# A change to a kernel

A Trainium2 kernel in Tile for eight cores. Each change is traced through the code before it is run; then its result is given, and at the end why.

## The inputs

From the reference program:

~~~python
kernel_name = 'mk_macaron_d1_jaxref_r8_813a41'
~~~

The reference program's inputs, by name, type and shape, before any split over the cores:

~~~text
L0_attn_x: bfloat16 [16, 512, 128]
L0_attn_Wq: bfloat16 [128, 128]
L0_attn_bq: bfloat16 [128]
L0_attn_Wk: bfloat16 [128, 128]
L0_attn_bk: bfloat16 [128]
L0_attn_Wv: bfloat16 [128, 128]
L0_attn_bv: bfloat16 [128]
L0_attn_Wo: bfloat16 [128, 128]
L0_attn_bo: bfloat16 [128]
L0_attn_head_mask: bfloat16 [16]
L0_ffn_gate_w: bfloat16 [8, 128]
L0_ffn_w_gate: bfloat16 [8, 128, 176]
L0_ffn_w_up: bfloat16 [8, 128, 176]
L0_ffn_w_down: bfloat16 [8, 176, 128]
L0_ffn_sw_gate: bfloat16 [128, 352]
L0_ffn_sw_up: bfloat16 [128, 352]
L0_ffn_sw_down: bfloat16 [352, 128]
~~~

## The kernel

This version passes the check below.

~~~python
import concourse.bass as bass
import concourse.tile as tile
from concourse import mybir
from concourse.masks import make_identity
BF = mybir.dt.bfloat16
HF = mybir.dt.float16
F32 = mybir.dt.float32
ACT = mybir.ActivationFunctionType
OP = mybir.AluOpType
AX = mybir.AxisListType
ET = mybir.EngineType
NB = 2
T = 512
NT = 4
D = 128
E = 8
F = 176
NR = 11
NS = 3
SF = 352
NC = NR + NS
Q = 256
SCALE = 8 ** -0.5
KAPPA = 7.1
RC_MIN, RC_MAX = 1e-34, 1e28
CHUNKS = [NR, NR + 1, NR + 2] + list(range(NR))
def input_shard_spec():
    return {"L0_attn_x": (("core_a", "core_b", "hbm"), None, None)}
class K:
    pass
def run(gen):
    for _ in gen:
        pass
class Fill:
    def __init__(self, rate):
        self.rate, self.credit, self.now, self.chains = rate, 0.0, 0, []
        self.hurry = self.hold = self.tail = False
        self.late, self.last = [], []
    def flush(self):
        late, self.late, self.last = self.late + self.last, [], []
        for f in late:
            f()
    def add(self, gen, front=False, want=None):
        c = K()
        c.gen, c.last = gen, self.now if want is None else self.now - 9
        c.want = next(gen, None) if want is None else want
        if c.want is not None:
            self.chains.insert(0, c) if front else self.chains.append(c)
    def step(self):
        self.now += 1
        self.credit = min(self.credit + self.rate, max(2.0, self.rate))
        self.bank, self.pair = False, 0
        for light in (True, False):
            for c in list(self.chains):
                self.serve(c, light)
    def serve(self, c, light):
        while c.want is not None:
            flags, wait = c.want
            if self.hold and "d" in flags:
                return
            wait = min(wait, 1) if self.hurry and "h" not in flags else wait
            need = 2 * flags.count("p") + flags.count("h")
            if (light and need) or self.pair + need > 2 or self.now - c.last < wait:
                return
            if ("a" in flags and self.bank) or ("h" in flags and self.credit < 1.0):
                return
            self.bank = self.bank or "a" in flags
            self.pair += need
            self.credit -= "h" in flags
            c.last = self.now
            c.want = next(c.gen, None)
        self.chains.remove(c)
    def drain(self, between=lambda: None, more=lambda: False):
        self.hurry, self.credit = True, -self.rate
        while more() or any(c.want[1] == 0 for c in self.chains):
            self.step()
            between()
            self.flush()
        self.hurry = False
def load_weights(s):
    nc, tc, ins, cp = s.nc, s.tc, s.ins, s.const
    s.xin = [cp.tile([128, NT, D], BF, name=f"xin{b}") for b in range(NB)]
    def load_x(b):
        nc.sync.dma_start(out=s.xin[b][:], in_=ins["L0_attn_x"][b].rearrange("(p t) d -> p t d", t=NT))
    def load(eng, name, shape, src, dt=BF):
        t = cp.tile(shape, dt, name=name)
        eng.dma_start(out=t[:], in_=src)
        return t
    load_x(0)
    s.gw = load(nc.scalar, "gw", [E, D], ins["L0_ffn_gate_w"][:, :])
    s.swg = cp.tile([128, NS * 128], BF, name="swg")
    s.swu = cp.tile([128, NS * 128], BF, name="swu")
    s.swd = cp.tile([128, NS, D], BF, name="swd")
    nc.scalar.dma_start(out=s.swg[:, 0:SF], in_=ins["L0_ffn_sw_gate"][:, :])
    nc.sync.dma_start(out=s.swu[:, 0:SF], in_=ins["L0_ffn_sw_up"][:, :])
    s.wg = load(nc.scalar, "wg", [128, E, F], ins["L0_ffn_w_gate"].rearrange("e d f -> d e f"))
    s.wu = load(nc.sync, "wu", [128, E, F], ins["L0_ffn_w_up"].rearrange("e d f -> d e f"))
    s.raw = {n: load(nc.sync, "raw" + n, [128, 128], ins["L0_attn_" + n][:, :]) for n in ("Wk", "Wq", "Wv", "Wo")}
    s.wd = load(nc.sync, "wd", [128, NR, D], ins["L0_ffn_w_down"].rearrange("e (r j) d -> (e r) j d", j=NR))
    nc.sync.dma_start(out=s.swd[:, 0:2, :], in_=ins["L0_ffn_sw_down"][0:256, :].rearrange("(c p) d -> p c d", p=128))
    nc.sync.dma_start(out=s.swd[0:96, 2, :], in_=ins["L0_ffn_sw_down"][256:352, :])
    load_x(1)
    def col(name, n):
        return load(nc.sync, name + "_c", [n, 1], ins["L0_attn_" + name].rearrange("(p o) -> p o", o=1))
    s.bq_b, s.bk_b, s.bv_b = col("bq", 128), col("bk", 128), col("bv", 128)
    s.hm_b = col("head_mask", 16)
    s.bo_b = load(nc.sync, "bo_r", [1, 128], ins["L0_attn_bo"].rearrange("(o d) -> o d", o=1))
    s.identh = cp.tile([128, 128], HF, name="identh")
    make_identity(nc, s.identh[:])
    s.ident = cp.tile([128, 128], BF, name="ident")
    nc.vector.tensor_copy(s.ident[:], s.identh[:])
    s.mhalf = cp.tile([128, NT], F32, name="mhalf")
    nc.vector.memset(s.mhalf[:], -0.5)
    s.tb = cp.tile([128, E], F32, name="tb")
    for e in range(E):
        nc.vector.memset(s.tb[:, e:e + 1], -1e-5 * e)
    s.onesq = cp.tile([128, 128], BF, name="onesq")
    nc.vector.memset(s.onesq[:], 1.0)
    s.zero = cp.tile([128, T], BF, name="zero")
    nc.vector.memset(s.zero[:], 0.0)
    nc.vector.memset(s.swg[:, SF:], 0.0)
    nc.vector.memset(s.swu[:, SF:], 0.0)
    nc.vector.memset(s.swd[96:128, 2, :], 0.0)
    s.kc = [[cp.tile([128, T], HF, name=f"kc{b}_{i}") for i in range(2)] for b in range(NB)]
    s.qm = [[cp.tile([128, 4, T], HF, name=f"qm{b}_{g}") for g in range(4)] for b in range(NB)]
    s.base = cp.tile([128, T], HF, name="qbase")
    s.vp = [cp.tile([128, NT, 16, 32], HF, name=f"vp{b}") for b in range(NB)]
    nc.vector.memset(s.vp[0][:], 0.0)
    nc.vector.memset(s.vp[0][:, :, :, 8:9], 1.0)
    warm(s, 9)
    ps = s.acc([128, 512], BF, "wT_ps")
    nc.tensor.transpose(ps[:, 0:E], s.gw[:], s.ident[0:E, 0:E])
    s.gwT = cp.tile([128, E], BF, name="gwT")
    nc.vector.tensor_copy(s.gwT[:], ps[:, 0:E])
def warm(s, n, pool=None):
    if not n:
        return
    po = s.po.tile([128, T], F32, name="po") if pool is None else s.gu.tile([128, T], F32, name="gu")
    for _ in range(n):
        s.nc.tensor.matmul(po[:], s.onesq[:], s.zero[:], start=True, stop=True)
def clear_pads(s):
    nc, cp = s.nc, s.const
    s.own = cp.tile([128, 16], F32, name="own")
    nc.gpsimd.memset(s.own[:], 1.0)
    nc.gpsimd.affine_select(out=s.own[:], in_=s.own[:], pattern=[[-8, 16]], compare_op=OP.is_ge,
                            fill=0.0, base=0, channel_multiplier=1)
    nc.gpsimd.affine_select(out=s.own[:], in_=s.own[:], pattern=[[8, 16]], compare_op=OP.is_ge,
                            fill=0.0, base=7, channel_multiplier=-1)
    s.selh = cp.tile([16, 128], BF, name="selh")
    nc.gpsimd.memset(s.selh[:], 1.0)
    nc.gpsimd.affine_select(out=s.selh[:], in_=s.selh[:], pattern=[[1, 128]], compare_op=OP.is_ge,
                            fill=0.0, base=0, channel_multiplier=-8)
    nc.gpsimd.affine_select(out=s.selh[:], in_=s.selh[:], pattern=[[-1, 128]], compare_op=OP.is_ge,
                            fill=0.0, base=7, channel_multiplier=8)
    s.wsq = cp.tile([128, 2, 128], BF, name="wsq")
    for i, n in enumerate(("Wk", "Wq")):
        nc.gpsimd.tensor_tensor(s.wsq[:, i, :], s.raw[n][:], s.raw[n][:], OP.mult)
    for b in range(NB):
        for i in range(2):
            nc.gpsimd.memset(s.kc[b][i][64:128, :], 1.0)
    nc.gpsimd.memset(s.vp[1][:], 0.0)
    nc.gpsimd.memset(s.vp[1][:, :, :, 8:9], 1.0)
def attn_weights(s):
    nc, cp, raw = s.nc, s.const, s.raw
    ps = s.acc([128, 4, 128], BF, "wT_ps")
    for i, n in enumerate(("Wk", "Wq", "Wv", "Wo")):
        nc.tensor.transpose(ps[:, i, :], raw[n][:], s.ident[:])
    yield
    wall = cp.tile([128, 4, 128], BF, name="wall")
    nc.vector.tensor_copy(wall[:], ps[:])
    s.wT = {n: wall[:, i, :] for i, n in enumerate(("Wk", "Wq", "Wv", "Wo"))}
    yield
    pw = s.acc([128, 512], F32, "ws_ps")
    nc.tensor.matmul(pw[:, 0:256], s.onesq[:], s.wsq[:].rearrange("p a b -> p (a b)"), start=True, stop=True)
    yield
    w2 = cp.tile([128, 2], F32, name="w2")
    nc.vector.tensor_reduce(w2[:], pw[:, 0:256].rearrange("p (a b) -> p a b", a=2), AX.X, OP.add)
    pr = cp.tile([128, 1], F32, name="w2p")
    nc.vector.tensor_scalar(pr[:], w2[:, 0:1], w2[:, 1:2], None, OP.mult)
    sh = cp.tile([128, 1], F32, name="shf")
    nc.gpsimd.tensor_tensor(sh[:], pr[:], s.mhalf[:, 0:1], OP.pow)
    s.bias = {}
    for n, b in (("bk", s.bk_b), ("bq", s.bq_b)):
        s.bias[n] = cp.tile([128, 1], F32, name=n + "_f")
        nc.vector.tensor_copy(s.bias[n][:], b[:])
    yield
    shift = cp.tile([128, 1], F32, name="shift")
    nc.vector.tensor_scalar(shift[:], sh[:], pr[:], -KAPPA / 128 / SCALE, OP.mult, OP.mult)
    nc.vector.tensor_scalar(s.base[:], s.identh[:, 64:65].to_broadcast([128, T]), shift[:], None, OP.mult)
    for b in range(NB):
        for g in range(4):
            nc.sync.dma_start(out=s.qm[b][g][:], in_=s.base[:].unsqueeze(1).to_broadcast([128, 4, T]))
    s.bvr = cp.tile([128, 128], BF, name="bvr")
    nc.vector.tensor_copy(s.bvr[:], s.bv_b[:].to_broadcast([128, 128]))
    yield
def out_weights(s):
    nc, cp = s.nc, s.const
    yield "a", 2
    pm = s.acc([128, 512], F32, "wm_ps")
    nc.tensor.matmul(pm[:, 0:1], s.selh[:], s.hm_b[:], start=True, stop=True)
    hm = cp.tile([128, 1], F32, name="hm")
    nc.vector.tensor_copy(hm[:], pm[:, 0:1])
    s.woT = cp.tile([128, 128], BF, name="woT")
    nc.vector.tensor_scalar(s.woT[:], s.wT["Wo"], hm[:], None, OP.mult)
    yield "a", 2
    pb = s.acc([128, 512], F32, "wb_ps")
    nc.tensor.matmul(pb[:, 0:128], s.bvr[:], s.woT[:], start=True, stop=False)
    nc.tensor.matmul(pb[:, 0:128], s.onesq[0:1, :], s.bo_b[:], start=False, stop=True)
    s.bfin = cp.tile([128, 128], F32, name="bfin")
    nc.vector.tensor_copy(s.bfin[:], pb[:, 0:128])
def norm_pair(s, x, t0, xn):
    nc = s.nc
    st = s.work.tile([128, 2, 6], F32, name="ln_st")
    mv = s.work.tile([128, 2, 2], F32, name="ln_mv")
    rs = s.work.tile([128, 2], F32, name="ln_rs")
    for t in range(2):
        nc.vector.bn_stats(st[:, t, :], x[:, t0 + t, :])
    for t in range(2):
        nc.vector.bn_aggr(mv[:, t, :], st[:, t, :])
    nc.vector.tensor_scalar(rs[:], mv[:, :, 1], 1e-5, None, OP.add)
    p = nc.gpsimd.tensor_tensor(rs[:], rs[:], s.mhalf[:, 0:2], OP.pow)
    def apply():
        for t in range(2):
            nc.vector.tensor_scalar(xn[:, t0 + t, :], x[:, t0 + t, :], mv[:, t, 0:1], rs[:, t:t + 1],
                                    OP.subtract, OP.mult)
    return p, apply
def norm_pieces(s, x, xn):
    yield "l", 0
    _, apply = norm_pair(s, x, 0, xn)
    yield "l", 2
    apply()
def layernorm(s, x, nt):
    xn = s.work.tile([128, NT, D], HF, name="ln_xn")
    parts = [norm_pair(s, x, t0, xn) for t0 in range(0, nt, 2)]
    for _, apply in parts:
        apply()
    return xn, parts[-1][0]
def flip(s, xn, nt, out):
    nc = s.nc
    ps = s.acc([128, NT, 128], HF, "tr_ps")
    for t in range(nt):
        nc.tensor.transpose(ps[:, t, :], xn[:, t, :], s.identh[:])
    return lambda: nc.vector.tensor_copy(out, ps[:, 0:nt, :].rearrange("p a b -> p (a b)"))
def logits(s, xT, nt):
    nc = s.nc
    sh = [128, nt, E]
    def tl(name, shape, dt=F32):
        return s.work.tile([128, NT] + shape, dt, name=name)[:, 0:nt]
    pl = s.acc([128, NT, E], F32, "rt_ps")[:, 0:nt]
    for t in range(nt):
        nc.tensor.matmul(pl[:, t, :], xT[:, 128 * t:128 * t + 128], s.gwT[:], start=True, stop=True)
    def rest():
        lg = tl("rt_lg", [E])
        nc.vector.tensor_tensor(lg, pl, s.tb[:].unsqueeze(1).to_broadcast(sh), OP.add)
        top = tl("rt_top", [8])
        for t in range(nt):
            nc.vector.max(top[:, t, :], lg[:, t, :])
        dl = tl("rt_dl", [E])
        nc.vector.tensor_tensor(dl, lg, top[:, :, 0:1].to_broadcast(sh), OP.subtract)
        mk = tl("rt_mk", [E])
        nc.vector.tensor_tensor(mk, lg, top[:, :, 1:2].to_broadcast(sh), OP.is_ge)
        return dl, mk
    return rest
def combine(s, dl, mk, nt):
    nc = s.nc
    sh = [128, nt, E]
    def tl(name, shape, dt=F32):
        return s.work.tile([128, NT] + shape, dt, name=name)[:, 0:nt]
    ex = tl("rt_ex", [E])
    nc.scalar.activation(ex, dl, ACT.Exp)
    def rest():
        return _combine(s, ex, mk, nt, tl, sh)
    return rest
def _combine(s, ex, mk, nt, tl, sh):
    nc = s.nc
    em = tl("rt_em", [E])
    nc.vector.tensor_tensor(em, ex, mk, OP.mult)
    s12 = tl("rt_s12", [])
    nc.vector.tensor_reduce(s12, em, AX.X, OP.add)
    z = tl("rt_z", [])
    nc.vector.tensor_reduce(z, ex, AX.X, OP.add)
    dn = tl("rt_dn", [])
    nc.vector.scalar_tensor_tensor(dn, z, 1e-20, s12, OP.mult, OP.add)
    rc = tl("rt_rc", [])
    nc.vector.reciprocal(rc, dn)
    cw = tl("rt_cw", [E])
    nc.vector.scalar_tensor_tensor(cw, em, 2.5, rc.unsqueeze(2).to_broadcast(sh), OP.mult, OP.mult)
    cr = tl("rt_cr", [E, 16], HF)
    nc.gpsimd.tensor_copy(cr, cw.unsqueeze(3).to_broadcast([128, nt, E, 16]))
    return cr
def spread(s, cr, nt, pc):
    nc = s.nc
    for t in range(nt):
        nc.tensor.matmul(pc[:, 128 * t:128 * t + 128], cr[:, t].rearrange("p e r -> p (e r)"), s.identh[:],
                         start=True, stop=True)
    return pc
def gate_up(s, c, xT, pg, pu):
    nc = s.nc
    wgv = s.wg[:].rearrange("d e (r j) -> d j (e r)", j=NR)
    wuv = s.wu[:].rearrange("d e (r j) -> d j (e r)", j=NR)
    lg = wgv[:, c] if c < NR else s.swg[:, 128 * (c - NR):128 * (c - NR) + 128]
    lu = wuv[:, c] if c < NR else s.swu[:, 128 * (c - NR):128 * (c - NR) + 128]
    nc.tensor.matmul(pg, lg, xT, start=True, stop=True)
    nc.tensor.matmul(pu, lu, xT, start=True, stop=True)
def down(s, h, t, py):
    nc = s.nc
    for k, c in enumerate(CHUNKS):
        lw = s.wd[:, c, :] if c < NR else s.swd[:, c - NR, :]
        nc.tensor.matmul(py, h[:, c, 128 * t:128 * t + 128], lw, start=k == 0, stop=k == NC - 1)
def ffn_fill(s, x, out):
    nc, w = s.nc, s.work
    n = 256
    xn = w.tile([128, 2, D], HF, name="ln_xn2")
    yield from norm_pieces(s, x, xn)
    yield "a", 1
    xT = w.tile([128, n], HF, name="ffn_xT")
    s.fill.late.append(flip(s, xn, 2, xT[:]))
    yield "a", 1
    lg, cr = [], []
    rest = logits(s, xT, 2)
    s.fill.late.append(lambda: lg.extend(rest()))
    yield "l", 1
    weigh = combine(s, *lg, 2)
    s.fill.late.append(lambda: cr.append(weigh()))
    h = s.hid.tile([128, NC, n], HF, name="ffn_h")
    cb = None
    held = []
    for k, c in enumerate(CHUNKS):
        if k == 5:
            yield "a", 1
            cb = w.tile([128, n], HF, name="ffn_cb")
            pc = spread(s, cr[0], 2, s.acc([128, T], F32, "rc_ps"))
            s.fill.late.append(lambda: nc.vector.tensor_copy(cb[:], pc[:, 0:n]))
        yield "h", 0
        gu = s.gu.tile([128, 2, n], F32, name="gu")
        gate_up(s, c, xT[:], gu[:, 0], gu[:, 1])
        a = w.tile([128, n], HF, name="ffn_a", bufs=4)
        def rest(gu=gu, a=a):
            th = w.tile([128, n], HF, name="ffn_th", bufs=4)
            nc.scalar.activation(th[:], gu[:, 0], ACT.Tanh, scale=0.5)
            nc.vector.scalar_tensor_tensor(a[:], th[:], 1.0, gu[:, 0], OP.add, OP.mult)
        def last(c=c, gu=gu, a=a, cb=cb):
            nc.vector.tensor_tensor(h[:, c], a[:], gu[:, 1], OP.mult)
            if c < NR:
                held.append(c)
            if cb is not None:
                for c2 in held:
                    nc.gpsimd.tensor_tensor(h[:, c2], h[:, c2], cb[:, 0:n], OP.mult)
                held.clear()
        s.fill.late.append(rest)
        s.fill.last.append(last)
    for t in range(2):
        yield "hd", 3 - 2 * t
        both = t == 0 and s.fill.tail
        ts = range(2) if both else [t]
        py = s.po.tile([128, 2, D], F32, name="po") if both else s.gu.tile([128, 2, D], F32, name="gu")
        for t2 in ts:
            down(s, h, t2, py[:, t2, :])
        def last(ts=ts, py=py):
            for t2 in ts:
                nc.vector.scalar_tensor_tensor(out[:, t2, :], py[:, t2, :], 0.25, x[:, t2, :], OP.mult, OP.add)
        s.fill.late.append(last)
        if both:
            break
def ffn_head(s, x, nt, head):
    xn = s.work.tile([128, nt, D], HF, name="ffh_xn")
    yield from norm_pieces(s, x, xn)
    yield "a", 1
    xT = s.work.tile([128, T], HF, name="ffw_xT")
    s.fill.late.append(flip(s, xn, nt, xT[:, 0:128 * nt]))
    yield "a", 1
    rest = logits(s, xT[:, 0:128 * nt], nt)
    s.fill.late.append(lambda: head.extend((xT, *rest())))
def ffn_wide(s, x, out, nt, head=None):
    nc, w = s.nc, s.work
    n = 128 * nt
    per = T // n
    first = head is None
    if first:
        xn, p = layernorm(s, x, nt)
        with s.tc.issue_after(p.ins):
            clear_pads(s)
        xT = w.tile([128, T], HF, name="ffw_xT")[:, 0:n]
        flip(s, xn, nt, xT)()
        dl, mk = logits(s, xT, nt)()
    else:
        xT, dl, mk = head[0][:, 0:n], head[1], head[2]
    h = s.hid.tile([128, NC, n], HF, name=f"ffw_h{nt}", bufs=1)
    groups = [CHUNKS[i:i + per] for i in range(0, NC, per)]
    if per == 2:
        groups = [[11, 12], [13]] + [[2 * i, 2 * i + 1] for i in range(5)] + [[10]]
    ps = {}
    def mm(gi):
        g = groups[gi]
        m = len(g) * n
        if gi % 3 == 2:
            pg, pu = (s.gu.tile([128, T], F32, name="gu")[:, 0:m] for _ in range(2))
        else:
            pt = s.sp.tile([128, 2, T], F32, name="sp")
            pg, pu = pt[:, 0, 0:m], pt[:, 1, 0:m]
        for k, c in enumerate(g):
            gate_up(s, c, xT, pg[:, k * n:(k + 1) * n], pu[:, k * n:(k + 1) * n])
        ps[gi] = pg, pu
    for gi in range(3):
        mm(gi)
    if first:
        warm(s, 3)
    cr = cb = pc = None
    held, py, done = [], [], 0
    def add_down(gi):
        if not py:
            py.append(s.po.tile([128, nt, D], F32, name="po"))
            keep(True)
        for c in groups[gi]:
            lw = s.wd[:, c, :] if c < NR else s.swd[:, c - NR, :]
            for t in range(nt):
                nc.tensor.matmul(py[0][:, t, :], h[:, c, 128 * t:128 * t + 128], lw,
                                 start=False, stop=c == groups[-1][-1] and t == nt - 1)
    def keep(start=False):
        nc.tensor.matmul(py[0][:].rearrange("p t d -> p (t d)"), s.onesq[:], s.zero[:, 0:n], start=start, stop=False)
    if not first:
        yield
    for gi, g in enumerate(groups):
        m = len(g) * n
        pg, pu = ps.pop(gi)
        a = w.tile([128, T], HF, name="ffw_a", bufs=3)
        c0 = g[0]
        hv = h[:, c0:c0 + len(g), :]
        av, uv = (v.rearrange("p (k n) -> p k n", n=n) for v in (a[:, 0:m], pu))
        if not first and gi == 0:
            cr = combine(s, dl, mk, nt)()
        if first and gi == 0:
            th = w.tile([128, T], HF, name="ffw_th", bufs=3)
            nc.scalar.activation(th[:, 0:m], pg, ACT.Tanh, scale=0.5)
            nc.vector.scalar_tensor_tensor(a[:, 0:m], th[:, 0:m], 1.0, pg, OP.add, OP.mult)
            nc.vector.scalar_tensor_tensor(hv, av, 0.5, uv, OP.mult, OP.mult)
            cr = combine(s, dl, mk, nt)()
        else:
            nc.scalar.activation(a[:, 0:m], pg, ACT.Silu)
            if gi % 2 == 0:
                us = w.tile([128, T], HF, name="ffw_u", bufs=3)
                nc.scalar.copy(us[:, 0:m], pu)
                uv = us[:, 0:m].rearrange("p (k n) -> p k n", n=n)
            nc.vector.tensor_tensor(hv, av, uv, OP.mult)
        if gi == 3:
            pc = spread(s, cr, nt, s.po.tile([128, T], F32, name="po"))
        if gi == 4:
            cb = w.tile([128, T], HF, name="rt_cb")
            nc.scalar.copy(cb[:, 0:n], pc[:, 0:n])
        if gi + 3 < len(groups):
            mm(gi + 3)
        if cb is not None:
            while done <= gi - (3 if gi + 3 < len(groups) else 1):
                add_down(done)
                done += 1
        if not first and 0 < done:
            keep()
        if c0 < NR:
            held.append((gi, hv, len(g)))
        if cb is not None:
            for i, hv2, lg in held:
                eng = nc.vector if i % 3 == 1 or i > len(groups) - 5 else nc.gpsimd
                eng.tensor_tensor(hv2, hv2, cb[:, 0:n].unsqueeze(1).to_broadcast([128, lg, n]), OP.mult)
            held = []
        yield
    for gi in range(done, len(groups)):
        add_down(gi)
    if first:
        warm(s, 14, s.gu)
    for t in range(nt):
        nc.vector.scalar_tensor_tensor(out[:, t, :], py[0][:, t, :], 0.5, x[:, t, :], OP.mult, OP.add)
        yield
def residual(s, b, x):
    s.nc.gpsimd.tensor_tensor(s.xb[b][:], x, s.bfin[:].unsqueeze(1).to_broadcast([128, NT, D]), OP.add)
def values(s, b, half, xT):
    nc = s.nc
    pv = s.acc([128, 2, 128], F32, "v_ps")
    for t in range(2):
        nc.tensor.matmul(pv[:, t, :], xT[:, 128 * t:128 * t + 128], s.wT["Wv"], start=True, stop=True)
    s.fill.late.append(lambda: nc.vector.tensor_copy(s.vp[b][:, 2 * half:2 * half + 2, :, 0:8],
                                                     pv[:].rearrange("p t (h d) -> p t h d", d=8)))
def scatter(s, b, k, q, cols, first=False):
    nc = s.nc
    for i in range(first, 2):
        nc.sync.dma_start(out=s.kc[b][i][0:64, cols], in_=k[64 * i:64 * i + 64, :])
    for h in range(4 * first, 16):
        r = 8 * (h % 8)
        nc.sync.dma_start(out=s.qm[b][h // 4][r:r + 8, h % 4, cols], in_=q[8 * h:8 * h + 8, :])
def qkv_first(s, xn, busy):
    nc = s.nc
    xT, q, k = (s.work.tile([128, T], HF, name=n, bufs=1) for n in ("at_xT", "at_q", "at_k"))
    cols = [slice(0, Q), slice(Q, T)]
    def project(half):
        c = cols[half]
        gu = s.gu.tile([128, 2, Q], F32, name="gu")
        for i, n in enumerate(("Wk", "Wq")):
            nc.tensor.matmul(gu[:, i, :], s.wT[n], xT[:, c], start=True, stop=True)
        if half:
            def move(out, rows, i, n):
                nc.vector.tensor_scalar(out[rows, c], gu[rows, i, :], s.bias[n][rows, :], None, OP.add)
        else:
            def move(out, rows, i, n):
                nc.scalar.activation(out[rows, c], gu[rows, i, :], ACT.Identity, bias=s.bias[n][rows, :])
            move(q, slice(0, 128), 1, "bq")
        move(s.kc[0][0], slice(0, 64), 0, "bk")
        def rest():
            if half:
                move(q, slice(0, 128), 1, "bq")
            else:
                group(c)
            move(k, slice(64, 128), 0, "bk")
            scatter(s, 0, k[:, c], q[:, c], c, True)
        return rest
    def group(c):
        for h in range(4):
            nc.vector.tensor_scalar(s.qm[0][0][0:32, h, c], q[0:32, c], s.own[0:32, h:h + 1], None, OP.mult)
    first = flip(s, xn[:, 0:2, :], 2, xT[:, cols[0]])
    warm(s, 2)
    first()
    rest = project(0)
    second = flip(s, xn[:, 2:4, :], 2, xT[:, cols[1]])
    warm(s, 5)
    rest()
    second()
    busy()
    yield "h", 0
    s.fill.late.append(project(1))
    yield "a", 1
    values(s, 0, 0, xT[:, cols[0]])
    yield "a", 1
    values(s, 0, 1, xT[:, cols[1]])
    yield "l", 1
    group(cols[1])
def qkv_second(s, b, half, x):
    nc, w = s.nc, s.work
    cols = slice(256 * half, 256 * half + 256)
    xs = x[:, 2 * half:2 * half + 2, :]
    xn = w.tile([128, 2, D], HF, name="ln_xn2")
    yield from norm_pieces(s, xs, xn)
    yield "a", 1
    xT = w.tile([128, 256], HF, name="at_xT2")
    s.fill.late.append(flip(s, xn, 2, xT[:]))
    yield "h", 1
    gu = s.gu.tile([128, 2, 256], F32, name="gu")
    kq = w.tile([128, 2, 256], HF, name="at_kq")
    for i, n in enumerate("kq"):
        nc.tensor.matmul(gu[:, i, :], s.wT["W" + n], xT[:], start=True, stop=True)
    def rest():
        for i, n in enumerate("kq"):
            nc.vector.tensor_scalar(kq[:, i, :], gu[:, i, :], s.bias["b" + n][:], None, OP.add)
        scatter(s, b, kq[:, 0, :], kq[:, 1, :], cols)
        s.loaded.add((b, half))
    s.fill.late.append(rest)
    yield "a", 1
    values(s, b, half, xT)
    yield "l", 2
    nc.gpsimd.tensor_tensor(s.xb[b][:, 2 * half:2 * half + 2, :], xs,
                            s.bfin[:].unsqueeze(1).to_broadcast([128, 2, D]), OP.add)
def head_out(s, b, qh, g, og, at):
    nc = s.nc
    yield "a", 2
    pt2 = s.acc([128, 2, 4, 32], BF, "tr_ps")
    for t in range(2):
        nc.tensor.transpose(pt2[:, t].rearrange("p j r -> p (j r)"), og[:, 128 * t:128 * t + 128], s.ident[:])
    def rest():
        rc = s.rcs[b][qh][:, g]
        nc.vector.reciprocal(rc, pt2[:, :, :, 8])
        nc.vector.tensor_tensor(at[:].rearrange("p t (g j d) -> p g t j d", g=4, d=8)[:, g],
                                pt2[:, :, :, 0:8], rc.unsqueeze(3).to_broadcast([128, 2, 4, 8]), OP.mult)
    s.fill.late.append(rest)
def project(s, b, qh, at, out):
    nc = s.nc
    yield "a", 1
    pa = s.acc([128, 2, 128], HF, "tr_ps")
    for t in range(2):
        nc.tensor.transpose(pa[:, t, :], at[:, t, :], s.identh[:])
    aT = s.work.tile([128, Q], HF, name="at_aT")
    s.fill.late.append(lambda: nc.vector.tensor_copy(aT[:], pa[:].rearrange("p a b -> p (a b)")))
    yield "a", 1
    pw = s.acc([128, 2, 128], F32, "wo_ps")
    for t in range(2):
        nc.tensor.matmul(pw[:, t, :], aT[:, 128 * t:128 * t + 128], s.woT[:], start=True, stop=True)
    s.fill.late.append(lambda: nc.vector.tensor_tensor(out, pw[:], s.xb[b][:, 2 * qh:2 * qh + 2, :], OP.add))
def chain(*gens):
    for g in gens:
        yield from g
def call(f, *args):
    yield "l", 1
    f(*args)
def attend(s, fill, x2, ready):
    nc = s.nc
    tiles = [(b, qh, g, kp2, jp) for b in range(NB) for qh in range(2) for g in range(4)
             for kp2 in range(2) for jp in range(2)]
    sps, pts = {}, {}
    st = K()
    def qk(i):
        b, qh, g, kp2, jp = tiles[i]
        qs = slice(Q * qh, Q * qh + Q)
        assert b == 0 or {(b, 0), (b, 1)} <= s.loaded, i
        sp = s.sp.tile([128, 2, 2, Q], F32, name="sp")
        for k in range(2):
            ks = slice(128 * (2 * kp2 + k), 128 * (2 * kp2 + k) + 128)
            nc.tensor.matmul(sp[:, k], s.kc[b][g // 2][:, ks], s.qm[b][g][:, 2 * jp:2 * jp + 2, qs],
                             start=True, stop=True)
        sps[i] = sp
    def ex(i):
        pts[i] = s.pp.tile([128, 2, 2, Q], BF, name="pt")
        nc.scalar.activation(pts[i][:], sps.pop(i)[:], ACT.Exp, scale=SCALE)
    def pv(i):
        b, qh, g, kp2, jp = tiles[i]
        if kp2 == 0:
            st.po = s.po.tile([128, Q], F32, name="po")
            if g == 0:
                st.at = s.work.tile([128, 2, 128], HF, name="at_at")
        for k in range(2):
            kt = 2 * kp2 + k
            for j in range(4):
                nc.tensor.matmul(st.po[32 * j:32 * j + 32, :], s.vp[b][:, kt, 4 * g + j, :],
                                 pts[i - 1 + j // 2][:, k, j % 2, :], start=kt == 0, stop=kt == NT - 1)
        pts.pop(i)
        pts.pop(i - 1)
        if kp2 == 1:
            og = s.work.tile([128, Q], BF, name="at_og")
            po = st.po
            if i + 1 < len(tiles):
                fill.late.append(lambda: nc.vector.tensor_copy(og[:], po[:]))
            else:
                nc.vector.tensor_copy(og[:], po[:])
            c = head_out(s, b, qh, g, og, st.at)
            if g == 3:
                c = chain(c, project(s, b, qh, st.at, x2[b][qh][:]), ready(b, qh))
            fill.add(c, front=g < 3)
    qk(0)
    for i in range(len(tiles)):
        if i + 1 < len(tiles):
            qk(i + 1)
        ex(i)
        fill.flush()
        if i >= 2 and i % 2 == 0:
            pv(i - 1)
        if i == 54:
            fill.rate = 1.5
        fill.step()
    pv(len(tiles) - 1)
def extremes(s, b, qh):
    i = 2 * b + qh
    r = s.rcs[b][qh][:].rearrange("p g t j -> p (g t j)")
    s.nc.vector.tensor_reduce(s.ext[:, 0, i:i + 1], r, AX.X, OP.max)
    s.nc.vector.tensor_reduce(s.ext[:, 1, i:i + 1], r, AX.X, OP.min)
def shift_flag(s):
    nc, tc = s.nc, s.tc
    w = s.work
    ext = s.ext
    bad = w.tile([128, 8], BF, name="fl_bad")
    nc.vector.tensor_scalar(bad[:, 0:4], ext[:, 0, :], RC_MAX, None, OP.is_gt)
    nc.vector.tensor_scalar(bad[:, 4:8], ext[:, 1, :], RC_MIN, None, OP.is_lt)
    ps = s.po.tile([128, 8], F32, name="po")
    nc.tensor.matmul(ps[:], s.onesq[:], bad[:], start=True, stop=True)
    mine = s.state.tile([128, 8], BF, name="fl_mine")
    nc.vector.tensor_copy(mine[:], ps[:])
    every = s.state.tile([128, 8, 8], BF, name="fl_every")
    with tc.collective(replica_groups=[list(range(8))], shared_outs=[every[:]], sems=1) as cc:
        (recv,) = cc.sems
        inc = cc.remote_dma_broadcast_einops(every[:], mine[:], remote_sem=recv, repeat="R p f -> S p R f")
        cc.wait_inc(recv, inc, acquire=[every[:]])
    s.every = every
def shift_count(s):
    nc, w, every = s.nc, s.work, s.every
    tot = w.tile([1, 1], F32, name="fl_tot")
    nc.vector.tensor_reduce(tot[:], every[0:1].rearrange("p r f -> p (r f)"), AX.X, OP.max)
    cnt = s.state.tile([1, 1], mybir.dt.int32, name="fl_cnt")
    nc.vector.tensor_copy(cnt[:], tot[:])
    s.cnt = cnt
def attention_max(s, b, qh, out):
    nc = s.nc
    w = s.work
    vp = s.vp[b]
    at = w.tile([128, 2, 128], HF, name="at_at")
    for t in range(2):
        q0 = Q * qh + 128 * t
        for hd in range(16):
            sp = s.sp.tile([128, T], F32, name="sp")
            nc.tensor.matmul(sp[:], s.qm[b][hd // 4][:, hd % 4, q0:q0 + 128], s.kc[b][hd // 8][:], start=True, stop=True)
            mx = w.tile([128, 1], F32, name="am_mx")
            nc.vector.tensor_reduce(mx[:], sp[:], AX.X, OP.max)
            ng = w.tile([128, 1], F32, name="am_ng")
            nc.vector.tensor_scalar(ng[:], mx[:], -SCALE, None, OP.mult)
            p = w.tile([128, T], BF, name="am_p")
            den = w.tile([128, 1], F32, name="am_den")
            nc.scalar.activation(p[:], sp[:], ACT.Exp, bias=ng[:], scale=SCALE, accum_out=den[:])
            tp = s.acc([128, NT, 128], BF, "tr_ps")
            for kt in range(NT):
                nc.tensor.transpose(tp[:, kt, :], p[:, 128 * kt:128 * kt + 128], s.ident[:])
            pT = w.tile([128, NT, 128], BF, name="am_pT")
            nc.vector.tensor_copy(pT[:], tp[:])
            po = s.po.tile([128, 8], F32, name="po")
            for kt in range(NT):
                nc.tensor.matmul(po[:], pT[:, kt, :], vp[:, kt, hd, 0:8], start=kt == 0, stop=kt == NT - 1)
            rc = w.tile([128, 1], F32, name="am_rc")
            nc.vector.reciprocal(rc[:], den[:])
            nc.vector.tensor_scalar(at[:, t, 8 * hd:8 * hd + 8], po[:], rc[:], None, OP.mult)
    s.fill = Fill(1.0)
    s.fill.add(project(s, b, qh, at, out))
    s.fill.drain(more=lambda: s.fill.chains)
def send(s, b, qh):
    nc, tc = s.nc, s.tc
    ev = s.state.tile([128, 8, 2 * D], BF, name=f"ev_{b}_{qh}")
    with tc.collective(replica_groups=[list(range(8))], shared_outs=[ev[:]], sems=1) as cc:
        (recv,) = cc.sems
        inc = cc.remote_dma_broadcast_einops(
            ev[:], s.x3[b][qh][:].rearrange("p t d -> p (t d)"), remote_sem=recv, repeat="R p f -> S p R f")
        cc.wait_inc(recv, inc, acquire=[ev[:]])
    ov = s.outs[0].rearrange("(r b) (p h t) d -> b h p r (t d)", b=NB, h=2, t=2)
    nc.sync.dma_start(out=ov[b, qh], in_=ev[:])
def kernel(tc, ins, outs):
    nc = tc.nc
    s = K()
    s.nc, s.tc, s.ins, s.outs = nc, tc, ins, outs
    s.loaded = set()
    with (
        tc.sbuf_pool(name="const", bufs=1) as const,
        tc.sbuf_pool(name="state", bufs=1) as state,
        tc.sbuf_pool(name="work", bufs=3) as work,
        tc.sbuf_pool(name="hid", bufs=3) as hid,
        tc.sbuf_pool(name="pp", bufs=5) as pp,
        tc.psum_pool(name="spool", bufs=2) as sp,
        tc.psum_pool(name="gupool", bufs=3) as gu,
        tc.psum_pool(name="popool", bufs=1) as po,
    ):
        s.const, s.state, s.work, s.hid, s.pp, s.sp, s.gu, s.po = const, state, work, hid, pp, sp, gu, po
        def acc(shape, dt, name):
            return gu.tile(shape, dt, name=name, tag="gu")
        s.acc = acc
        load_weights(s)
        x1 = [state.tile([128, NT, D], F32, name=f"x1_{b}") for b in range(NB)]
        s.rcs = [[state.tile([128, 4, 2, 4], F32, name=f"rc_{b}_{q}") for q in range(2)] for b in range(NB)]
        s.xb = [state.tile([128, NT, D], F32, name=f"xb_{b}") for b in range(NB)]
        x2 = [[state.tile([128, 2, D], F32, name=f"x2_{b}_{q}") for q in range(2)] for b in range(NB)]
        s.x3 = [[state.tile([128, 2, D], BF, name=f"x3_{b}_{q}") for q in range(2)] for b in range(NB)]
        s.ext = state.tile([128, 2, 4], F32, name="fl_ext")
        def ffn1(b, half):
            sl = slice(2 * half, 2 * half + 2)
            return ffn_fill(s, s.xin[b][:, sl, :], x1[b][:, sl, :])
        def ffn2(b, q):
            return chain(ffn_fill(s, x2[b][q][:], s.x3[b][q][:]), call(send, s, b, q))
        halves = [ffn1(1, half) for half in range(2)]
        wants = [next(h) for h in halves]
        s.fill = fill = Fill(2.0)
        def half_done(half):
            if half:
                fill.rate = 1.5
            fill.add(qkv_second(s, 1, half, x1[1][:]), front=True)
        with tc.manual_schedule(engines={ET.PE, ET.Activation, ET.DVE, ET.Pool}):
            wide = ffn_wide(s, s.xin[0][:], x1[0][:], NT)
            prep = attn_weights(s)
            for gi in range(NC):
                next(wide)
                if gi in (0, 1, 5, 6, 7):
                    next(prep, None)
                if gi in (4, 7, 8, 9):
                    wants[0] = next(halves[0])
                if gi in (6, 10, 11, 12):
                    wants[1] = next(halves[1])
                fill.flush()
            run(prep)
            fill.add(chain(halves[0], call(half_done, 0)), want=wants[0])
            fill.step()
            weigh, *late = fill.late
            fill.late = []
            xn = work.tile([128, NT, D], HF, name="ln_xn")
            next(wide)
            next(wide)
            apply0 = norm_pair(s, x1[0], 0, xn)[1]
            next(wide)
            next(wide)
            apply1 = norm_pair(s, x1[0], 2, xn)[1]
            late.pop(0)()
            fill.last.pop(0)()
            apply0()
            apply1()
            def busy():
                late.pop(0)()
                fill.last.pop(0)()
            first = qkv_first(s, xn, busy)
            first_wants = next(first)
            weigh()
            fill.add(first, front=True, want=first_wants)
            fill.add(chain(halves[1], call(half_done, 1)), want=wants[1])
            fill.add(chain(out_weights(s), call(residual, s, 0, x1[0][:])))
            head = []
            def ready(b, qh):
                c = call(extremes, s, b, qh)
                return chain(c, ffn2(b, qh) if (b, qh) != (1, 1) else ffn_head(s, x2[1][1][:], 2, head))
            fill.rate = 1.75
            attend(s, fill, x2, ready)
            fill.rate = 1.0
            fill.hold = True
            fill.drain(lambda: warm(s, 0 if head else 3), lambda: len(head) < 3)
            fill.hold, fill.tail = False, True
        with tc.manual_schedule(engines={ET.PE, ET.Activation, ET.DVE}):
            for k, _ in enumerate(ffn_wide(s, x2[1][1][:], s.x3[1][1][:], 2, head)):
                fill.flush()
                if k == 3:
                    shift_flag(s)
                if k in (0, 2):
                    fill.now += 9
                    fill.credit = 2.0
                    fill.step()
            fill.drain(more=lambda: fill.chains)
            shift_count(s)
        send(s, 1, 1)
        bad = nc.values_load(s.cnt[:], min_val=0, max_val=128)
        with tc.If(bad > 0):
            for b in range(NB):
                for q in range(2):
                    attention_max(s, b, q, x2[b][q][:])
                    s.fill = Fill(1.0)
                    s.fill.add(ffn2(b, q))
                    s.fill.drain(more=lambda: s.fill.chains)
~~~

## The check

Each version is built for the chip and then run in the instruction-level simulator with its race detector on. The run must end, and the outputs must be finite and agree with the reference within bounds. A version can fail by a data race, a semaphore race, a deadlock, NaN or inf, wrong values, a read of memory that it has not written, or a refusal by the build. The simulator fills memory that was never written with NaN and refuses most reads of bytes that still belong to an earlier tile. Tile gives a tile its slot at its first write; tiles of one tag take their slots in the order in which the code first writes them, while other ready work may be reordered; a deadlock over slots is found when the kernel is built.

## Change 1, to the kernel above

~~~diff
--- before.py
+++ after.py
@@ -317,15 +317,16 @@
     s.fill.late.append(flip(s, xn, 2, xT[:]))
     yield "a", 1
     lg, cr = [], []
-    rest = logits(s, xT, 2)
-    s.fill.late.append(lambda: lg.extend(rest()))
-    yield "l", 1
-    weigh = combine(s, *lg, 2)
-    s.fill.late.append(lambda: cr.append(weigh()))
+    judge = logits(s, xT, 2)
+    s.fill.late.append(lambda: lg.extend(judge()))
     h = s.hid.tile([128, NC, n], HF, name="ffn_h")
     cb = None
     held = []
     for k, c in enumerate(CHUNKS):
+        if k == 2:
+            yield "l", 1
+            weigh = combine(s, *lg, 2)
+            s.fill.late.append(lambda: cr.append(weigh()))
         if k == 5:
             yield "a", 1
             cb = w.tile([128, n], HF, name="ffn_cb")
@@ -765,7 +766,7 @@
             run(prep)
             fill.add(chain(halves[0], call(half_done, 0)), want=wants[0])
             fill.step()
-            weigh, *late = fill.late
+            late = fill.late
             fill.late = []
             xn = work.tile([128, NT, D], HF, name="ln_xn")
             next(wide)
@@ -783,14 +784,15 @@
                 fill.last.pop(0)()
             first = qkv_first(s, xn, busy)
             first_wants = next(first)
-            weigh()
             fill.add(first, front=True, want=first_wants)
             fill.add(chain(halves[1], call(half_done, 1)), want=wants[1])
             fill.add(chain(out_weights(s), call(residual, s, 0, x1[0][:])))
             head = []
             def ready(b, qh):
                 c = call(extremes, s, b, qh)
-                return chain(c, ffn2(b, qh) if (b, qh) != (1, 1) else ffn_head(s, x2[1][1][:], 2, head))
+                if (b, qh) == (1, 1):
+                    return chain(ffn_head(s, x2[1][1][:], 2, head), c)
+                return chain(ffn2(b, qh), c)
             fill.rate = 1.75
             attend(s, fill, x2, ready)
             fill.rate = 1.0
~~~

### Trace

1. Hunks in order.
- Hunk 1 (`ffn_fill`): the router closure becomes `judge`. `combine` with its `weigh` moves from before the chunk loop to `k == 2`, behind `yield "l", 1`. It touches work tags `rt_dl`, `rt_mk`, `rt_ex`, `rt_cr`, and the yield order that decides when `gu`-tag PSUM tiles are written.
- Hunk 2 (`kernel`): `weigh, *late = fill.late` becomes `late = fill.late`.
- Hunk 3: `weigh()` is removed. `ready` now puts `extremes` after `ffn2` or `ffn_head` instead of before. It touches `s.rcs`, `s.ext`, `x2`, and the first yield that follows `project`.

2. Hunk 2: does the list still hold what is popped? `halves[0]` is advanced at gi 4, 7, 8, 9 to norm, apply, flip, logits. It now stops at `("h", 0)` of k=0, where it used to stop at `("l", 1)`. At `fill.step()`, credit is min(0+2, 2)=2. The light pass returns because `need` is 1. The heavy pass serves k=0 (pair 1, credit 1) and k=1 (pair 2, credit 0). The next want is `("l", 1)` with `now - last` = 0, so it returns. `fill.late` is [rest0, rest1] and `fill.last` is [last0, last1]. One pair is popped before `apply0()`, the other in `busy`. Four entries, four pops; the following `fill.late = []` rebinds and does not empty `late`. The removed `weigh()` has no counterpart left in the list, so the removal matches.

3. Hunk 1: is `lg` filled when `combine(s, *lg, 2)` runs? The lambda goes to `late` at the logits step. After logits the chain may take k=0 and k=1 in the same step, but `yield "l", 1` at k=2 needs a later step, and a `flush` runs between steps in both `attend` and `drain`. The loop's `def rest` no longer rebinds the name that the lambda closes over, since that is now `judge`. Closed by `yield "l", 1`.

4. Is `cr[0]` set at k=5? After combine, k=2 and k=3 may follow in the same step (pair 2). k=4 needs another step, and `yield "a", 1` yet another. `flush` has run `cr.append(weigh())` by then.

5. PSUM slots: one step may now write `rt_ps`, `gu` k=0 and `gu` k=1 from one chain. `self.bank` allows one "a" and `self.pair + need > 2` caps "h" at two, so at most three tiles of tag `gu` arise per step against bufs=3. All their readers are in `late` or `last`, which are flushed before the next step. In the prologue the PSUM tile order is unchanged, because `combine` has no PSUM tile.

6. Could `rt_dl` and `rt_mk` (bufs=3) block, now that they live until k=2? Pending at once are `halves[0]` and `halves[1]`. `ffn2(0,0)` is added around i=16, by when about 28 credits at rate 1.75 have been spent on the older chains. Three pending at most, so no fourth write waits on a later combine. This does not close a cycle.

7. Hunk 3: what separates the write of `x2` from its first read? In `project` the last yield is `"a", 1`. After it the code emits the `pw` matmuls and then only queues the write: `s.fill.late.append(lambda: nc.vector.tensor_tensor(out, pw[:], ...))` with `out` = `x2[b][qh][:]`. The instruction is not emitted until the next `flush`. Formerly the chain went on to `call(extremes, ...)`, whose `yield "l", 1` forced a later step and hence a flush. Now the chain is `chain(c, project(...), ready(b, qh))` with `ready` beginning in `ffn2`, so in `ffn_fill`, so in `norm_pieces`, whose first line is `yield "l", 0`.

8. Run `serve` by hand for (0,0). Tile index 0·32+0·16+3·4+2+1 = 15; `pv(15)` is emitted at i=16 and the chain is added with `c.last = now`.
- Step i=16: `head_out` wants wait 2, `now - last` = 1, return.
- From i=17, as the bank allows: `head_out`, then on later steps the two halves of `project`, each `"a", 1`.
- On the second half, `c.last = self.now`, then `c.want = next(c.gen, None)` emits the `pw` matmuls, queues the lambda, ends `project` and returns `("l", 0)` from `norm_pieces`.
- The `while c.want is not None` loop continues in the same call. Flags are "l", `wait` is 0, `need` is 0, and `self.now - c.last < wait` is 0 < 0, false. `hold` is false and the "a" and "h" tests do not apply. So `next` runs again in the same step.

That call executes `norm_pair(s, x, 0, xn)`: `nc.vector.bn_stats(st[:, t, :], x[:, t0 + t, :])` on `x2[0][0]` for t=0 and 1, with `bn_aggr` and the `pow` after it.

9. Does anything write `x2[0][0]` earlier? The only writers are `project`'s lambda in `attend` and the one in `attention_max`, which is emitted after everything else. `x2` is a state-pool tile with no memset. The flush that emits the write comes at i+1, after the `bn_stats` in program order. Tile derives dependencies from the order in which code is traced, so the later write becomes a write after a read and cannot supply the data. The `bn_stats` reads memory never written, on every schedule. The same happens for (0,1) and (1,0), and for (1,1) through `ffn_head`, which also starts in `norm_pieces`.

10. Remaining place: is `s.ext` complete at `shift_flag`? For (1,1), `extremes` waits one step and is served at k=0. For (1,0), the chain is held at `"hd"` if it gets there only in the drain. In that case k=0 serves both downs, k=2 serves `send`, and `extremes` (`"l", 1`, same step, 0 < 1) is left over. `shift_flag` at k=3 would then read `ext[:, :, 2]` unwritten, since the next step is in the final drain. That is a second fault of the same kind, met later and dependent on the exact credit count.

11. Weighing: hunks 1 and 2 hold up. Hunk 3 removes the one-step gap between `project`'s deferred write and the norm that reads `x2`. The read precedes any write on every schedule and is the first fault met; the possible stale `ext` column comes after it. NaN would follow from it, but the unwritten read comes first. The forecast is a read of memory never written.

Verdict before the run: it reads memory that it has not written, or goes out of bounds (chance of passing: 3 in 100).

### Result

The version read memory that it had not written, or went out of bounds.

~~~text
concourse.bass_interp.WorkerFailure: Worker process crashed during simulation: 1 (exit code 1), 2 (exit code 1), 3 (exit code 1), 4 (exit code 1), 5 (exit code 1), 6 (exit code 1), 7 (exit code 1), 8 (exit code 1)
Worker 1 raised RuntimeError: Attempt to read data for sbuf tensor x2_0_0_219 (id: 54) accessed memory that's uninitialized
(The other workers' errors are in this exception's `raised`, and on stderr.)
~~~

## Trying a fix

Steps 7 to 9 found it: x2_0_0_219 is `x2[0][0]`, read by `bn_stats` before `project`'s queued write is flushed. A one-step gap must open `ready`. Step 10's column 2 of `s.ext` is mended too, by letting `extremes` follow `send` in one step.

~~~diff
--- before.py
+++ after.py
@@ -790,8 +790,11 @@
             head = []
             def ready(b, qh):
-                c = call(extremes, s, b, qh)
+                def c():
+                    yield "l", 0
+                    extremes(s, b, qh)
+                gap = call(lambda: None)
                 if (b, qh) == (1, 1):
-                    return chain(ffn_head(s, x2[1][1][:], 2, head), c)
-                return chain(ffn2(b, qh), c)
+                    return chain(gap, ffn_head(s, x2[1][1][:], 2, head), c())
+                return chain(gap, ffn2(b, qh), c())
             fill.rate = 1.75
             attend(s, fill, x2, ready)
~~~

The empty `call` restores the `("l", 1)` wait, so a flush emits the `x2` write before `norm_pair`. If (1,0) is held at `"hd"`, k=0 serves its downs and k=2 serves `send` and then `extremes`, whose wait is 0, before `shift_flag` at k=3. No tile is added. What remains is the other part of the change: `combine` at k=2 and its slots, where the step counts appear to hold. Chance of passing: 86 in 100.

The patched version passed the check.

The pass confirms that the one-step gap removes the unwritten read. It does not show that column 2 of `s.ext` was ever at risk, nor does it prove hunk 1 alone; the patched version was not run on a chip. The order added is needed, and `extremes` stays behind `ffn2` and `ffn_head`. What is given up is starting the norm in `project`'s last step. A yield with a wait of 1 at the end of `project` would also serve; one with a wait of 0 would not.

## Why change 1 failed

The deciding rule comes from the code: a write left in `fill.late` exists only after `flush`, and a wait of 0 does not force one.

In the passing kernel the `yield "l", 1` of `call(extremes, ...)` stopped the chain until a later step, and so protected the norm without being written for that purpose.

A chip would be harmed: the mean and variance would come from whatever bytes the slot held. This follows from the emitted order (not run).

The trace in hindsight. Two details of the trace are false, in steps 5 and 6, and neither decided the verdict. Steps 7 to 9 decided it, and the message confirms the tile.

Step 6's "about 28 credits" is false: `min(self.credit + self.rate, max(2.0, self.rate))` caps the credit at 2 and each "h" spends a whole 1, so 16 steps that start from 0 spend at most 24. Its conclusion stands, since a deadlock over slots is found when the kernel is built and this version reached the simulation. Step 5's "All their readers are in `late` or `last`" is too wide: `out_weights` emits its copies of `pm` and `pb` at once, which frees those slots no later.

Step 10's second fault was rightly left conditional, and no run showed it. The patched version closes that path: with a wait of 0, `extremes` is served in the same step as `send`, at k=2 in the case that step 10 describes, and so before `shift_flag`.

To carry over. When a change reorders generators whose writes are queued for a later flush, check that some yield between the queued write and its reader still forces a step; waits of 0 alone can let the reader be emitted first.
